# A change to a kernel

A Trainium2 kernel in raw Bass. Each change is traced through the code before it is run; then its result is given, and at the end why.

## The inputs

From the reference program:

~~~python
kernel_name = 'mk_macaron_d1_jaxref_r8_8325b7'
~~~

The reference program's inputs, by name, type and shape:

~~~text
L0_attn_x: float32 [32, 256, 128]
L0_attn_A_log: float32 [128, 16]
L0_attn_B_param: float32 [128, 16]
L0_attn_C_param: float32 [128, 16]
L0_attn_log_dt: float32 [128]
L0_attn_in_w: float32 [256, 128]
L0_attn_in_b: float32 [256]
L0_attn_out_w: float32 [128, 128]
L0_attn_out_b: float32 [128]
L0_attn_ln_g: float32 [128]
L0_attn_ln_b: float32 [128]
L0_ffn_gamma_x: float32 [128]
L0_ffn_gamma_slot: float32 [128]
L0_ffn_slot_embeds: float32 [8, 64, 128]
L0_ffn_w1: float32 [128, 512]
L0_ffn_w2: float32 [512, 128]
~~~

## The kernel

This version passes the check below. Parts that the changes do not touch are left out, as marked.

~~~python
import math
from contextlib import ExitStack
import concourse.bass as bass
from concourse import mybir
F32 = mybir.dt.float32
F32R = mybir.dt.float32r
F16 = mybir.dt.float16
BF16 = mybir.dt.bfloat16
ALU = mybir.AluOpType
ACT = mybir.ActivationFunctionType
AX = mybir.AxisListType.X
P = 128
LN_EPS = 1e-5
RMS_EPS = 1e-12
LOG_A_MIN = math.log(1e-8)
# ... lines 16 to 21 stand in the diff
    TT = SEQ // P
    NT = NB * TT
    NS = A_log.shape[1]
    SLOTS = slot_embeds.shape[0] * slot_embeds.shape[1]
    ST = SLOTS // P
    HID = w1.shape[1]
    HT = HID // P
    assert D == P and TT == 2 and ST == 4 and HT == 4 and NB % 2 == 0
    CH = 8
    NCH = D // CH
    RING = 6
    LAG0 = SEQ // 2 - 1
    KP = 384
# ... lines 35 to 38 left out
    resp_dram = nc.dram_tensor("resp_dram", [D, 2, KP], F16, kind="Internal")
    ctx = ExitStack()
    with ctx:
        def sb(name, shape, dt=F32, where=ctx):
            return where.enter_context(nc.sbuf_tensor(name, shape, dt))
        def psum(name, shape):
            return ctx.enter_context(nc.psum_tensor(name, shape, F32))
        def sem(name):
            return ctx.enter_context(nc.semaphore(name))
# ... lines 48 to 53 left out
        w2s = sb("w2s", [P, HT, D])
        seh = sb("seh", [P, SLOTS], F32R)
        sel = sb("sel", [P, SLOTS], F32R)
        inT = sb("inT", [P, 2 * D])
        binh = sb("binh", [P, 2 * D], F32R)
        oneh = sb("oneh", [P, P], F32R)
        outT = sb("outT", [P, D])
        obias = sb("obias", [P, D])
        respp = sb("respp", [P, 2, KP], F16)
        mean_var = sb("mean_var", [P, 2, TT, 2])
        floor_var = sb("floor_var", [P, 2, TT])
        scale_x = sb("scale_x", [P, 2, TT])
# ... lines 66 to 72 stand in the diff
        mhalf = sb("mhalf", [P, ST])
        bn6 = sb("bn6", [P, 2, 6])
        bnm = sb("bnm", [P, 2, 6])
        u = sb("u", [P, D, 2, 2 * NB], F16)
        z = sb("z", [P, 2, NB, D])
        xm = sb("xm", [P, TT, D])
        xc = sb("xc", [P, TT, D])
        mT = sb("mT", [P, 2 * SEQ])
        upd = sb("upd", [P, TT, D])
        sig = sb("sig", [P, TT, D])
        rsig = sb("rsig", [P, TT, D])
        xn = sb("xn", [P, 2, TT, D + 1], F32)
        xTh = sb("xTh", [P, 2, SEQ], F32R)
# ... lines 86 to 97 stand in the diff
        nrowmax = sb("nrowmax", [P, TT], F32)
        rowsum = sb("rowsum", [P, 2, TT], F32)
        rrow = sb("rrow", [P, TT], F32)
        hrrow = sb("hrrow", [P, 2, TT], F32)
        rslot = sb("rslot", [P, 2, 2], F32)
        setup = ExitStack()
        raw_w1 = sb("raw_w1", [P, HID], F32, setup)
        raw_se = sb("raw_se", [P, ST, D], F32, setup)
        raw_in = sb("raw_in", [P, 2, D], F32, setup)
        raw_out = sb("raw_out", [P, D], F32, setup)
        gslot = sb("gslot", [P, D], F32, setup)
        gxrow = sb("gxrow", [P, D], F32, setup)
        grow = sb("grow", [P, D], F32, setup)
        brow = sb("brow", [P, D], F32, setup)
        gxcol = sb("gxcol", [P, 1], F32, setup)
        inb = sb("inb", [P, 2], F32, setup)
        Alog = sb("Alog", [P, NS], F32, setup)
# ... lines 115 to 120 stand in the diff
        sef = sb("sef", [P, ST], F32, setup)
        se_n = sb("se_n", [P, ST, D], F32, setup)
        w1g = sb("w1g", [P, HID], F32, setup)
        lags = sb("lags", [P, SEQ], F32, setup)
        half = sb("half", [P, NS], F32, setup)
        powers = sb("powers", [P, NS, SEQ], F32, setup)
        resp = sb("resp", [P, SEQ], F32, setup)
# ... lines 128 to 143 left out
        oscale = sb("oscale", [P, 1], F32, setup)
        brep = sb("brep", [P, 2 * D], F32, setup)
        setup.close()
        toep = sb("toep", [P, RING, CH, 2, SEQ], F16)
        res, resb, yg, updc = xc, xm, mT[:, SEQ:].rearrange("p (h d) -> p h d", h=TT), sig
        bankL = psum("bankL", [P, TT, SLOTS])
        bankT = psum("bankT", [P, 2, 512])
        bankH = psum("bankH", [P, 2, 512])
        bankM = psum("bankM", [P, 2, 512])
# ... lines 153 to 165 stand in the diff
        resp_out = sem("resp_out")
        toep_s = [sem(f"toep{c}") for c in range(RING)]
        bn_s, mv_s, var_s, scale_s = (sem(n) for n in ("bn_s", "mv_s", "var_s", "scale_s"))
        mbn_s, mag_s, mvar_s = (sem(n) for n in ("mbn_s", "mag_s", "mvar_s"))
        xn_s, xT_ps, xTh_s, xT_s = (sem(n) for n in ("xn_s", "xT_ps", "xTh_s", "xT_s"))
        LT_ps, L_ps, Ld_ps = (sem(n) for n in ("LT_ps", "L_ps", "Ld_ps"))
        cmax_s, ncmax_s, rmax_s, nrmax_s = (sem(n) for n in ("cmax_s", "ncmax_s", "rmax_s", "nrmax_s"))
        Ec_s, Ed_s, EcT_ps, EcT_s = (sem(n) for n in ("Ec_s", "Ed_s", "EcT_ps", "EcT_s"))
        rrow_s, hrrow_s = sem("rrow_s"), sem("hrrow_s")
        slots_ps, rslot_s, slots_s = (sem(n) for n in ("slots_ps", "rslot_s", "slots_s"))
        sT_ps, sTh_s, sT_s = (sem(n) for n in ("sT_ps", "sTh_s", "sT_s"))
        h_ps, gelu_s, proc_ps, proc_s = (sem(n) for n in ("h_ps", "gelu_s", "proc_ps", "proc_s"))
        out_ps, x_s = sem("out_ps"), sem("x_s")
        mscale_s, xc_s, xm_s, mT_ps, mT_s = (sem(n) for n in ("mscale_s", "xc_s", "xm_s", "mT_ps", "mT_s"))
        uz_ps, e_s, zc_s, uh_s, u_s = (sem(n) for n in ("uz_ps", "e_s", "zc_s", "uh_s", "u_s"))
        e1_s, sig_s, z_s = (sem(n) for n in ("e1_s", "sig_s", "z_s"))
        conv_ps, y_s = sem("conv_ps"), sem("y_s")
        yg_s, ygT_ps, ygT_s, o_ps = (sem(n) for n in ("yg_s", "ygT_ps", "ygT_s", "o_ps"))
        rc_s, res_s, resb_s, upd_s, updc_s, mixed = (sem(n) for n in ("rc_s", "res_s", "resb_s", "upd_s", "updc_s", "mixed"))
        stored = sem("stored")
# ... lines 186 to 196 left out
        def i_is(i, n):
            return type(i) is int and i == n
# ... lines 199 to 212 left out
        u32 = u[:, :, :, :].rearrange("p c s n -> p (c s n)").bitcast(F32).rearrange("p (c n) -> p c n", n=2 * NB)
# ... lines 214 to 218 left out
        def conv_rounds(eng, chunk):
# ... lines 220 to 222 left out
            for s in range(NCH - CONV_ROUNDS * RING):
                chunk(CONV_ROUNDS * RING + s, s, CONV_ROUNDS)
        @block.sync
        def _(sp):
            sp.dma_start(raw_se[:, :, :], slot_embeds.rearrange("e t d -> (e t) d")
                         .rearrange("(s p) d -> p s d", p=P)).then_inc(w_se, 16)
            for c in range(XCH):
                sp.dma_start(x[:, c * XB * TT:(c + 1) * XB * TT, :],
# ... lines 231 to 237 stand in the diff
            sp.wait_ge(mix_set, 1)
            for c in range(NCH):
                s = c % RING
                if c >= RING:
                    sp.wait_ge(conv_ps, c - RING + 1)
                for part in range(2):
                    src = bass.AP(resp_dram, c * CH * 2 * KP + part * KP,
                                  [[1, P], [2 * KP, CH], [1, SEQ]])
                    sp.dma_start(toep[:, s, :, part, :], src).then_inc(toep_s[s], 16)
            with sp.Fori(0, NB // 2, 1) as j:
                sp.wait_ge(x_s, j * 2 + (NB + 2))
                sp.dma_start(out_dram[:, bass.ds(j * 4, 4), :], x[:, bass.ds(j * 4, 4), :]).then_inc(stored, 16)
            sp.wait_ge(stored, 16 * (NB // 2))
        @block.gpsimd
        def _(pool):
# ... lines 253 to 263 left out
            pool.memset(mhalf[:, :], -0.5).then_inc(consts, 1)
            pool.memset(half[:, :], 0.5).then_inc(consts, 1)
            pool.memset(mone[:, :], -1.0).then_inc(consts, 1)
            pool.wait_ge(consts, 10)
            count = [0]
            def link(ins):
                count[0] += 1
                ins.then_inc(pool_seq, 1)
                pool.wait_ge(pool_seq, count[0])
            pool.wait_ge(se_floor, 1)
            pool.tensor_tensor(sef[:, :], ms[:, :], mhalf[:, :], ALU.pow).then_inc(se_scale, 1)
# ... lines 275 to 278 left out
            def gains():
# ... lines 280 to 289 left out
                pool.tensor_scalar(cb[:, :], cb[:, :], rcbs[:, 0:1], None, ALU.mult).then_inc(cbs_s, 1)
# ... lines 291 to 302 left out
            def response_parts():
                pool.memset(respp[:, :, 0:LAG0], 0.0).then_inc(resp_s, 1)
                pool.memset(respp[:, :, LAG0 + SEQ:KP], 0.0).then_inc(resp_s, 1)
                pool.tensor_copy(respp[:, 0, LAG0:LAG0 + SEQ], resp[:, :]).then_inc(resp_s, 1)
                pool.wait_ge(resp_s, 3)
                pool.tensor_tensor(respp[:, 1, LAG0:LAG0 + SEQ], resp[:, :], respp[:, 0, LAG0:LAG0 + SEQ],
                                   ALU.subtract).then_inc(resp_s, 1)
            def centred(dst, b, done, value):
                t = b * TT
                pool.tensor_tensor(dst, tile(t, TT), nmean[:, bass.ds(t, TT)].unsqueeze(2).to_broadcast([P, TT, D]),
                                   ALU.add).then_inc(done, 1)
                pool.wait_ge(done, value)
# ... lines 315 to 319 left out
            def body1(i, par, has):
                if has(-2):
                    pool.wait_ge(mscale_s, i - 1)
                    if has(-3):
                        pool.wait_ge(mT_ps, i - 2)
                    centred(xc[:, :, :], i - 2, xc_s, i - 1)
                    pool.tensor_tensor(xm[:, :, :], xc[:, :, :], mix_scale[:, par, :].unsqueeze(2).to_broadcast([P, TT, D]),
                                       ALU.mult).then_inc(xm_s, 1)
# ... lines 328 to 340 stand in the diff
                    if i_is(i, q):
# ... lines 342 to 380 stand in the diff
            act.wait_ge(w_ssm, 64)
            act.activation(expA[:, :], Alog[:, :], ACT.Exp).then_inc(ssm_exp, 1)
# ... lines 383 to 388 stand in the diff
                act.activation(powers[:, n, :], lags[:, :], ACT.Exp, scale=logA[:, n:n + 1]).then_inc(powers_s, 1)
            def second_half(base, i):
                act.wait_ge(sT_ps, i + (base + 1))
                act.activation(sTh[:, :], bankM[:, 0, :], ACT.Copy).then_inc(sTh_s, 1)
                for k in range(HT):
                    act.wait_ge(h_ps, i * HT + (base * HT + k + 1))
                    act.activation(hT[:, k, :], h_bank(k), ACT.Gelu).then_inc(gelu_s, 1)
            def combine_weights(base, i, nxt):
                act.wait_ge(nrmax_s, i + (base + 2))
# ... lines 398 to 406 stand in the diff
                if has(1):
                    combine_weights(0, i, 1 - par)
# ... lines 409 to 416 stand in the diff
                    act.activation(u_part(0, i - 2), uz[:, :, 0, :], ACT.Copy).then_inc(uh_s, 1)
                    if has(-3):
                        act.wait_ge(e1_s, i - 2)
                    act.activation(sig[:, :, :], uz[:, :, 1, :], ACT.Exp, scale=-1.0).then_inc(e_s, 1)
                    act.activation(z[:, :, bass.ds(i - 2, 1), :].rearrange("p h o c -> p h (o c)"), uz[:, :, 1, :],
                                   ACT.Copy).then_inc(zc_s, 1)
            def body2(i, par, has):
                if has(0):
                    second_half(NB, i)
                if has(1):
                    combine_weights(NB, i, 1 - par)
# ... lines 428 to 435 stand in the diff
                act.wait_ge(conv_ps, c + 1)
                act.activation(y_of(c * CH, CH), conv_bank(s), ACT.Copy).then_inc(y_s, 1)
            conv_rounds(act, take_y)
            steps(act, body2, **FFN2)
        @block.vector
        def _(dve):
            count = [0]
            def link(ins):
                count[0] += 1
                ins.then_inc(dve_seq, 1)
# ... lines 446 to 452 stand in the diff
            dve.wait_ge(se_sum, 1)
            dve.tensor_scalar(ms[:, :], ss[:, :], 1.0 / D, RMS_EPS * RMS_EPS / D, ALU.mult, ALU.max).then_inc(se_floor, 1)
            def slots_scale():
                dve.wait_ge(se_row, 1)
                dve.wait_ge(se_scale, 1)
                for s in range(ST):
                    e = dve.tensor_scalar(se_n[:, s, :], se_n[:, s, :], sef[:, s:s + 1], None, ALU.mult)
                e.then_inc(se_row, 1)
            def slots_parts():
                dve.wait_ge(seT_ps, 1)
                link(dve.tensor_copy(seh[:, :], bankH[:, 0, :]))
                dve.tensor_tensor(sel[:, :], bankH[:, 0, :], seh[:, :].bitcast(F32), ALU.subtract).then_inc(se_s, 1)
            def w1_parts():
                dve.wait_ge(w_w1, 32)
                dve.wait_ge(w1h_s, 1)
                link(dve.tensor_scalar(w1g[:, :], raw_w1[:, :], gxcol[:, 0:1], None, ALU.mult))
                dve.tensor_tensor(w1l[:, :], w1g[:, :], w1h[:, :].bitcast(F32), ALU.subtract).then_inc(w1_s, 1)
            def in_rows():
                dve.wait_ge(w_io, 112)
                link(dve.tensor_tensor(inw[:, :, :], raw_in[:, :, :],
                                       brow[:, :].unsqueeze(1).to_broadcast([P, 2, D]), ALU.mult))
                link(dve.reduce_sum(bias[:, :], inw[:, :, :], AX))
                link(dve.tensor_tensor(bias[:, :], bias[:, :], inb[:, :], ALU.add))
                link(dve.tensor_tensor(inw[:, :, :], raw_in[:, :, :],
                                       grow[:, :].unsqueeze(1).to_broadcast([P, 2, D]), ALU.mult))
                link(dve.tensor_tensor(insq[:, 0, :], inw[:, 0, :], inw[:, 0, :], ALU.mult))
                link(dve.reduce_sum(n2[:, :], insq[:, 0, :], AX))
                dve.tensor_scalar(n2[:, :], n2[:, :], float(D) * 1.01, 1e-30, ALU.mult, ALU.max).then_inc(n2_s, 1)
            def in_scale():
                dve.wait_ge(n2_s, 1)
                dve.wait_ge(nrm_s, 1)
                link(dve.tensor_scalar(nbias[:, :], bias[:, 0:1], -1.0, None, ALU.mult))
                link(dve.tensor_tensor(nbias[:, :], bias[:, 0:1], nbias[:, :], ALU.max))
                link(dve.scalar_tensor_tensor(out=ubound[:, :], in0=n2[:, :], scalar=nrm[:, 0:1], in1=nbias[:, :],
                                              op0=ALU.mult, op1=ALU.add))
                link(dve.tensor_scalar(ubound[:, :], ubound[:, :], 1.0 / HALF, None, ALU.mult))
                link(dve.reciprocal(rub[:, :], ubound[:, :]))
                link(dve.tensor_scalar(inw[:, 0, :], inw[:, 0, :], rub[:, 0:1], None, ALU.mult))
                link(dve.tensor_scalar(bias[:, 0:1], bias[:, 0:1], rub[:, 0:1], None, ALU.mult))
                dve.wait_ge(cbs_s, 1)
# ... lines 493 to 508 stand in the diff
                if has(0):
                    dve.wait_ge(sTh_s, i + (base + 1))
                    dve.tensor_tensor(sTl[:, :], bankM[:, 0, :], sTh[:, :].bitcast(F32), ALU.subtract).then_inc(sT_s, 1)
                if has(1):
                    if first and has(-1):
                        dve.wait_ge(x_s, i)
                    if not first and has(3):
                        dve.wait_ge(mixed, i + 4)
                    dve.wait_ge(LT_ps, i + (base + 2))
                    dve.reduce_max(colmax[:, :], LT, AX).then_inc(cmax_s, 1)
                    dve.wait_ge(L_ps, i + (base + 2))
                    dve.reduce_max(rowmax[:, :], bankL[:, :, :], AX).then_inc(rmax_s, 1)
                    dve.wait_ge(rmax_s, i + (base + 2))
                    dve.tensor_scalar(nrowmax[:, :], rowmax[:, :], -1.0, None, ALU.mult).then_inc(nrmax_s, 1)
                    dve.wait_ge(cmax_s, i + (base + 2))
                    dve.tensor_scalar(ncolmax[:, :], colmax[:, :], -1.0, None, ALU.mult).then_inc(ncmax_s, 1)
# ... lines 525 to 528 left out
                if first and i_is(i, -2):
                    slots_scale()
                if has(2):
                    dve.wait_ge(xT_ps, i + (base + 3))
                    dve.tensor_copy(xTh[:, par, :], bankM[:, 1, 0:SEQ]).then_inc(xTh_s, 1)
                    dve.wait_ge(xTh_s, i + (base + 3))
                    dve.tensor_tensor(xTl[:, par, :], bankM[:, 1, 0:SEQ], xTh[:, par, :].bitcast(F32),
                                      ALU.subtract).then_inc(xT_s, 1)
# ... lines 537 to 548 stand in the diff
                    if first and i_is(i, 2):
                        for c in range((i + 3) // XB + 1, XCH):
                            dve.wait_ge(x_in_s[c], 16)
                    for t in range(TT):
                        e = dve.bn_stats(bn6[:, t, :], tile((i + 3) * TT + t).rearrange("p o d -> p (o d)"))
                    e.then_inc(bn_s, 1)
                again = first and has(-1)
                if again:
# ... lines 557 to 578 stand in the diff
                    e.then_inc(mv_s, 1)
                if again:
                    for t in range(TT):
# ... lines 582 to 589 stand in the diff
                                      LN_EPS * RMS_EPS * RMS_EPS / D, None, ALU.max).then_inc(var_s, 1)
                if again:
                    dve.wait_ge(mag_s, i)
                    dve.tensor_scalar(mix_var[:, 0, nxt, :], new_mv[:, :, 1], 1.0 + LN_EPS, LN_EPS * LN_EPS,
                                      ALU.mult, ALU.add)
                    dve.tensor_scalar(mix_var[:, 1, nxt, :], new_mv[:, :, 1], LN_EPS, None, ALU.add).then_inc(mvar_s, 1)
                    dve.tensor_scalar(nmean[:, bass.ds((i - 1) * TT, TT)], new_mv[:, :, 0], -1.0, None, ALU.mult)\
# ... lines 597 to 599 left out
                if first and has(-2):
                    uz = bankM[:, 0, :].rearrange("p (h r c) -> p h r c", h=2, r=2)
                    dve.wait_ge(uh_s, i - 1)
                    dve.wait_ge(zc_s, i - 1)
                    dve.tensor_tensor(u_part(1, i - 2), uz[:, :, 0, :], u_part(0, i - 2), ALU.subtract).then_inc(u_s, 1)
                if not first and has(4):
                    dve.wait_ge(resb_s, i + 5)
                    dve.wait_ge(o_ps, i + 5)
                    dve.tensor_tensor(upd[:, :, :], bankM[:, 0, 0:SEQ].rearrange("p (h d) -> p h d", h=2),
                                      resb[:, :, :], ALU.add).then_inc(upd_s, 1)
                    dve.wait_ge(upd_s, i + 5)
                    dve.tensor_scalar(updc[:, :, :], upd[:, :, :], CLIP, -CLIP, ALU.min, ALU.max).then_inc(updc_s, 1)
# ... lines 612 to 621 stand in the diff
                    dve.tensor_tensor(slots_n[:, :, :].rearrange("p (a s) d -> p a s d", a=2), slot_ps[:, :, :, 0:D],
                                      rslot[:, :, :].unsqueeze(3).to_broadcast([P, 2, 2, D]), ALU.mult)\
                       .then_inc(slots_s, 1)
                if has(3):
                    dve.wait_ge(scale_s, i + (base + 4))
                    for t in range(TT):
                        e = dve.tensor_scalar(xn[:, nxt, t, 0:D].unsqueeze(1), tile((i + 3) * TT + t),
                                              mean_var[:, nxt, t, 0:1], scale_x[:, nxt, t:t + 1],
                                              ALU.subtract, ALU.mult)
                    e.then_inc(xn_s, 1)
                if has(0):
                    dve.wait_ge(hrrow_s, i + (base + 1))
                    dve.wait_ge(out_ps, i + (base + 1))
                    for t in range(TT):
                        n = i * TT + t
                        e = dve.scalar_tensor_tensor(out=tile(n), in0=bankM[:, 1, t * D:(t + 1) * D].unsqueeze(1),
# ... lines 638 to 663 stand in the diff
                for r in range(2):
                    pe.transpose(bankM[:, 0, r * D:(r + 1) * D], inw[:, r, :], ident[:, :])
                    pe.matmul(bankH[:, 0, r * D:(r + 1) * D], bias[:, r:r + 1].to_broadcast([P, P]), ident[:, :],
                              start=True, stop=True)
                pe.transpose(bankM[:, 0, 2 * D:3 * D], raw_out[:, :], ident[:, :]).then_inc(inT_ps, 1)
            def ffn_body(base, i, par, has):
                first = base == 0
                nxt = 1 - par
                side = has(-2) if first else has(4)
                n_side = i - 1 if first else i + 5
                if has(1):
                    pe.wait_ge(xT_s, i + (base + 2))
                    if first and i_is(i, -1):
                        pe.wait_ge(se_s, 1)
                    if has(0):
                        pe.wait_ge(EcT_s, i + (base + 1))
                    for s in range(ST):
                        e = pe.matmul(LT[:, s, :], seh[:, s * P:(s + 1) * P], xTh[:, nxt, :], start=True, stop=True)
# ... lines 682 to 689 stand in the diff
                        pe.wait_ge(upd_s, min(i + 4, NB) if type(i) is int else i + 4)
                    for s in range(ST):
                        e = pe.transpose(bankM[:, 0, s * P:(s + 1) * P], slots_n[:, s, :], ident[:, :])
                    e.then_inc(sT_ps, 1)
                if has(1):
                    for t in range(TT):
                        e = split3(pe, bankL[:, t, :], xTh[:, nxt, t * P:(t + 1) * P], xTl[:, nxt, t * P:(t + 1) * P],
                                   seh[:, :], sel[:, :])
                    e.then_inc(L_ps, 1)
                if has(2):
# ... lines 700 to 704 left out
                    for t in range(TT):
                        e = pe.transpose(bankM[:, 1, t * P:(t + 1) * P], xn[:, par, t, 0:D], ident[:, :])
                    e.then_inc(xT_ps, 1)
                if first and i_is(i, -2):
                    set_up_slots()
                if has(0):
# ... lines 711 to 717 stand in the diff
                        split3(pe, h_bank(k), w1h[:, k * P:(k + 1) * P], w1l[:, k * P:(k + 1) * P],
                               sTh[:, :], sTl[:, :]).then_inc(h_ps, 1)
                    for k in range(2):
                        pe.wait_ge(gelu_s, i * HT + (base * HT + 2 + k))
                        project(k)
                if side:
                    if has(0):
                        pe.wait_ge(gelu_s, i * HT + (base * HT + HT))
# ... lines 726 to 731 left out
                    else:
                        pe.wait_ge(yg_s, n_side)
                        for t in range(TT):
                            e = pe.transpose(bankH[:, 0, t * P:(t + 1) * P], yg[:, t, :], ident[:, :])
                        e.then_inc(ygT_ps, 1)
                if has(0):
                    pe.wait_ge(gelu_s, i * HT + (base * HT + HT))
                    project(2)
                    project(3).then_inc(proc_ps, 1)
                if has(1):
                    pe.wait_ge(Ec_s, i * TT + ((base + 2) * TT))
                    pe.wait_ge(ncmax_s, i + (base + 2))
                    for t in range(TT):
                        for s in range(ST):
                            e = pe.matmul(bankL[:, t, s * P:(s + 1) * P], ncolmax[:, s:s + 1].to_broadcast([P, P]),
                                          identb[:, :], start=False, stop=True, skip_group_check=True)
                    e.then_inc(Ld_ps, 1)
                    for s in range(ST):
                        for t in range(TT):
                            e = pe.transpose(LT[:, s, t * P:(t + 1) * P], E_c[:, t, s * P:(s + 1) * P], ident[:, :])
                    e.then_inc(EcT_ps, 1)
                if first and i_is(i, 1):
# ... lines 754 to 759 stand in the diff
                        dst = bankM[:, 0, t * 2 * D:(t + 1) * 2 * D]
                        pe.matmul(dst, oneh[:, :], binh[:, :], start=True, stop=False, skip_group_check=True)
                        pe.matmul(dst[:, 0:D], mT[:, SEQ + t * P:SEQ + (t + 1) * P], inT[:, 0:D],
                                  start=False, stop=True, skip_group_check=True)
                        e = pe.matmul(dst[:, D:2 * D], mT[:, t * P:(t + 1) * P], inT[:, D:2 * D],
                                      start=False, stop=True, skip_group_check=True)
                    e.then_inc(uz_ps, 1)
                if side and not first:
                    pe.wait_ge(ygT_s, n_side)
                    if not has(0) and has(3):
                        pe.wait_ge(upd_s, i + 4)
                    for t in range(TT):
                        e = pe.matmul(bankM[:, 0, t * D:(t + 1) * D], mT[:, t * P:(t + 1) * P], outT[:, :],
                                      start=True, stop=True)
                    e.then_inc(o_ps, 1)
                if has(0):
                    pe.wait_ge(proc_s, i + (base + 1))
                    if has(2):
                        pe.wait_ge(xT_s, i + (base + 3))
# ... lines 779 to 786 stand in the diff
                        for t in range(TT):
                            e = pe.matmul(slot_ps[:, s // 2, s % 2, 0:D + 1], E_d[:, t, s * P:(s + 1) * P],
                                          xn[:, nxt, t, :], start=(t == 0), stop=(t == TT - 1))
                    e.then_inc(slots_ps, 1)
                if has(0):
                    combine(par, 1).then_inc(out_ps, 1)
# ... lines 793 to 799 left out
            pe.wait_ge(u_s, NB)
            pe.wait_ge(x_s, NB)
            def convolve(g, s, j):
                pe.wait_ge(toep_s[s], j * 32 + 32)
                pe.wait_ge(y_s, g + 1)
                for c in range(CH):
                    dst = conv_bank(s)[:, c, :]
# ... lines 807 to 838 left out
~~~

## The check

Each version is built for the chip and then run in the instruction-level simulator with its race detector on. The run must end, and the outputs must be finite and agree with the reference within bounds. A version can fail by a data race, a semaphore race, a deadlock, NaN or inf, wrong values, a read of memory that it has not written, or a refusal by the build. The simulator fills memory that was never written with NaN and refuses most reads of bytes that still belong to an earlier tile. The race detector takes semaphore waits and drains, with what follows from them, as order. Queue order serves between TensorE's matmuls and transposes, except in the row-tile case below; on another engine it does not order a compute instruction's write after an earlier compute instruction's read, whatever the distance. It also counts as data races, when nothing orders them, two engines on one PSUM bank and 32-partition quadrant, reads included; two matmuls from different row tiles of one tiling mode into one bank and quadrant; and two Pool instructions in which different Q7 cores both read or both write the same 16 partitions, the cores being counted from each operand's start partition. A wait on an engine's compute instruction covers its earlier compute instructions. Most reads of SBUF or PSUM bytes last written under another tensor's name are refused, padding included.

## Change 1, to the kernel above

~~~diff
--- before.py
+++ after.py
@@ -16,6 +16,7 @@
 DT_MIN, DT_MAX = 1e-4, 1.0
 CLIP = 10.0
 HALF = 4096.0
+WIDE = 32768.0
 def macaron_kernel(nc, x_in, A_log, B_param, C_param, log_dt, in_w, in_b, out_w, out_b,
                    ln_g, ln_b, gamma_x, gamma_slot, slot_embeds, w1, w2, out):
     NB, SEQ, D = x_in.shape
@@ -66,7 +67,6 @@
         new_mv = sb("new_mv", [P, TT, 2])
         mix_var = sb("mix_var", [P, 2, 2, TT])
         mix_scale = sb("mix_scale", [P, 2, TT])
-        mone = sb("mone", [P, 1])
         res2 = sb("res2", [P, TT, D])
         nmean = sb("nmean", [P, NT])
         rstd = sb("rstd", [P, NT])
@@ -86,12 +86,15 @@
         xTl = sb("xTl", [P, 2, SEQ], F32R)
         E_c = sb("E_c", [P, TT, SLOTS], F32)
         E_d = sb("E_d", [P, TT, SLOTS], F32)
-        E_cT = sb("E_cT", [P, 2, ST, SEQ], F32)
+        E_cTh = sb("E_cTh", [P, 2, ST, SEQ], F16)
+        E_cTl = sb("E_cTl", [P, 2, ST, SEQ], F16)
         slots_n = sb("slots_n", [P, ST, D], F32)
         sTh = sb("sTh", [P, SLOTS], F32R)
         sTl = sb("sTl", [P, SLOTS], F32R)
         hT = sb("hT", [P, HT, SLOTS], F32)
-        proc = sb("proc", [P, ST, D], F32)
+        proch = sb("proch", [P, ST, D], F16)
+        procl = sb("procl", [P, ST, D], F16)
+        cscale = sb("cscale", [P, 1])
         colmax = sb("colmax", [P, ST], F32)
         ncolmax = sb("ncolmax", [P, ST], BF16)
         rowmax = sb("rowmax", [P, TT], F32)
@@ -115,6 +118,16 @@
         Bp = sb("Bp", [P, NS], F32, setup)
         Cp = sb("Cp", [P, NS], F32, setup)
         ldt = sb("ldt", [P, 1], F32, setup)
+        mone = sb("mone", [P, 1], F32, setup)
+        raw_w2 = sb("raw_w2", [P, HT, D], F32, setup)
+        w1sq = sb("w1sq", [P, HID], F32, setup)
+        w2sq = sb("w2sq", [P, HT, D], F32, setup)
+        w1sum = sb("w1sum", [P, 1], F32, setup)
+        ones = sb("ones", [P, P], F32, setup)
+        w2max = sb("w2max", [P, 1], F32, setup)
+        b2 = sb("b2", [P, 1], F32, setup)
+        rb = sb("rb", [P, 1], F32, setup)
+        bscale = sb("bscale", [P, 1], F32, setup)
         sq = sb("sq", [P, ST, D], F32, setup)
         ss = sb("ss", [P, ST], F32, setup)
         ms = sb("ms", [P, ST], F32, setup)
@@ -153,13 +166,15 @@
         LT = bankT[:, :, :].rearrange("p a (s t) -> p (a s) t", t=SEQ)
         SC = 130
         slot_ps = bankH[:, :, 0:2 * SC].rearrange("p a (s c) -> p a s c", c=SC)
-        w_se, w_w1, w_w2, w_ssm, w_io = (sem(n) for n in ("w_se", "w_w1", "w_w2", "w_ssm", "w_io"))
+        w_se, w_g, w_w1, w_w2, w_ssm, w_io = (sem(n) for n in ("w_se", "w_g", "w_w1", "w_w2", "w_ssm", "w_io"))
         x_in_s = [sem(f"x_in{c}") for c in range(XCH)]
         consts = sem("consts")
         dve_seq = sem("dve_seq")
         pool_seq = sem("pool_seq")
         se_sum, se_floor, se_scale, se_row = (sem(n) for n in ("se_sum", "se_floor", "se_scale", "se_row"))
         seT_ps, se_s, w1h_s, w1_s = (sem(n) for n in ("seT_ps", "se_s", "w1h_s", "w1_s"))
+        wsum_s, bound_ps, b2_s, rb_s, w2_s = (sem(n) for n in ("wsum_s", "bound_ps", "b2_s", "rb_s", "w2_s"))
+        bias_s, ones_s, rstd_s, EcTh_s, proch_s = (sem(n) for n in ("bias_s", "ones_s", "rstd_s", "EcTh_s", "proch_s"))
         n2_s, nrm_s, in_row, inT_ps, mix_set = (sem(n) for n in ("n2_s", "nrm_s", "in_row", "inT_ps", "mix_set"))
         ssm_exp, logA_s, powers_s, cbs_s = (sem(n) for n in ("ssm_exp", "logA_s", "powers_s", "cbs_s"))
         resp_s = sem("resp_s")
@@ -231,7 +246,19 @@
                              x_dram[:, c * XB * TT:(c + 1) * XB * TT, :]).then_inc(x_in_s[c], 16)
                 if c == 0:
                     sp.dma_start(raw_w1[:, :], w1).then_inc(w_w1, 16)
-                    sp.dma_start(w2s[:, :, :], w2.rearrange("(k p) d -> p k d", p=P)).then_inc(w_w2, 16)
+                    for dst, src in ((Alog, A_log), (Bp, B_param), (Cp, C_param)):
+                        sp.dma_start(dst[:, :], src).then_inc(w_ssm, 16)
+                    sp.dma_start(ldt[:, :], log_dt.rearrange("(d o) -> d o", o=1)).then_inc(w_ssm, 16)
+                    sp.dma_start(raw_w2[:, :, :], w2.rearrange("(k p) d -> p k d", p=P)).then_inc(w_w2, 16)
+                if c == 1:
+                    sp.dma_start(raw_in[:, :, :], in_w.rearrange("(r p) d -> p r d", p=P)).then_inc(w_io, 16)
+                    for r in range(2):
+                        sp.dma_start(inb[:, r:r + 1], in_b[r * P:(r + 1) * P].rearrange("(p o) -> p o", o=1))\
+                          .then_inc(w_io, 16)
+                    sp.dma_start(grow[:, :], ln_g.partition_broadcast(P)).then_inc(w_io, 16)
+                    sp.dma_start(brow[:, :], ln_b.partition_broadcast(P)).then_inc(w_io, 16)
+                    sp.dma_start(raw_out[:, :], out_w).then_inc(w_io, 16)
+                    sp.dma_start(obias[:, :], out_b.partition_broadcast(P)).then_inc(w_io, 16)
             sp.wait_ge(resp_s, 4)
             sp.dma_start(resp_dram[:, :, :], respp[:, :, :]).then_inc(resp_out, 16)
             sp.wait_ge(resp_out, 16)
@@ -328,13 +355,16 @@
                 ffn_scale(0, i, par, has)
                 if has(-1):
                     pool.wait_ge(mvar_s, 2 * i)
-                    pool.tensor_tensor(rstd[:, bass.ds((i - 1) * TT, TT)], mix_var[:, 1, 1 - par, :], mhalf[:, 0:TT],
-                                       ALU.pow)
                     pool.tensor_tensor(mix_scale[:, 1 - par, :], mix_var[:, 0, 1 - par, :], mhalf[:, 0:TT],
                                        ALU.pow).then_inc(mscale_s, 1)
+                    pool.tensor_tensor(rstd[:, bass.ds((i - 1) * TT, TT)], mix_var[:, 1, 1 - par, :], mhalf[:, 0:TT],
+                                       ALU.pow).then_inc(rstd_s, 1)
                 if i_is(i, -2):
                     gains()
                 if i_is(i, -1):
+                    pool.wait_ge(b2_s, 1)
+                    pool.tensor_tensor(rb[:, :], b2[:, :], mhalf[:, 0:1], ALU.pow).then_inc(rb_s, 1)
+                if i_is(i, 0):
                     pool.wait_ge(n2_s, 1)
                     pool.tensor_tensor(nrm[:, :], n2[:, :], mhalf[:, 0:1], ALU.pow).then_inc(nrm_s, 1)
                 for q in range(2):
@@ -342,39 +372,42 @@
                         response(q)
                 if i_is(i, 2):
                     response_parts()
+            def residual(i, has):
+                c = i + 4
+                if has(3):
+                    pool.wait_ge(upd_s, c)
+                centred(res[:, :, :], c, rc_s, i + 5)
+                pool.tensor_tensor(res2[:, :, :], res[:, :, :],
+                                   rstd[:, bass.ds(c * TT, TT)].unsqueeze(2).to_broadcast([P, TT, D]),
+                                   ALU.mult).then_inc(res_s, 1)
+                pool.wait_ge(res_s, i + 5)
+                pool.tensor_tensor(resb[:, :, :], res2[:, :, :], obias[:, :].unsqueeze(1).to_broadcast([P, TT, D]),
+                                   ALU.add).then_inc(resb_s, 1)
             def body2(i, par, has):
+                if i_is(i, -4):
+                    residual(i, has)
+                    pool.wait_ge(z_s, NB)
+                    pool.wait_ge(y_s, NCH + RING)
                 if has(4):
-                    c = i + 4
                     if has(3):
-                        pool.wait_ge(upd_s, c)
-                    centred(res[:, :, :], c, rc_s, i + 5)
-                    pool.tensor_tensor(res2[:, :, :], res[:, :, :],
-                                       rstd[:, bass.ds(c * TT, TT)].unsqueeze(2).to_broadcast([P, TT, D]),
-                                       ALU.mult).then_inc(res_s, 1)
-                    pool.wait_ge(res_s, i + 5)
-                    pool.tensor_tensor(resb[:, :, :], res2[:, :, :], obias[:, :].unsqueeze(1).to_broadcast([P, TT, D]),
-                                       ALU.add).then_inc(resb_s, 1)
+                        pool.wait_ge(ygT_ps, i + 4)
+                    y = u32[:, :, :].rearrange("p c (h b) -> p h c b", h=2)[:, :, :, bass.ds(i + 4, 1)]
+                    pool.tensor_tensor(yg[:, :, :], y.rearrange("p h c o -> p h (c o)"),
+                                       z[:, :, bass.ds(i + 4, 1), :].rearrange("p h o c -> p h (o c)"),
+                                       ALU.mult).then_inc(yg_s, 1)
+                    if not i_is(i, -4):
+                        residual(i, has)
                 ffn_scale(NB, i, par, has)
             steps(pool, body1, **FFN1)
             pool.wait_ge(mT_ps, NB)
-            pool.wait_ge(mscale_s, NB)
+            pool.wait_ge(rstd_s, NB)
             steps(pool, body2, **FFN2)
         @block.scalar
         def _(act):
-            act.dma_start(gslot[:, :], gamma_slot.partition_broadcast(P)).then_inc(w_se, 16)
-            act.dma_start(gxrow[:, :], gamma_x.partition_broadcast(P)).then_inc(w_se, 16)
+            act.dma_start(gslot[:, :], gamma_slot.partition_broadcast(P)).then_inc(w_g, 16)
+            act.dma_start(gxrow[:, :], gamma_x.partition_broadcast(P)).then_inc(w_g, 16)
             act.dma_start(gxcol[:, :], gamma_x.rearrange("(d o) -> d o", o=1)).then_inc(w_w1, 16)
-            for dst, src in ((Alog, A_log), (Bp, B_param), (Cp, C_param)):
-                act.dma_start(dst[:, :], src).then_inc(w_ssm, 16)
-            act.dma_start(ldt[:, :], log_dt.rearrange("(d o) -> d o", o=1)).then_inc(w_ssm, 16)
-            act.dma_start(raw_in[:, :, :], in_w.rearrange("(r p) d -> p r d", p=P)).then_inc(w_io, 16)
-            for r in range(2):
-                act.dma_start(inb[:, r:r + 1], in_b[r * P:(r + 1) * P].rearrange("(p o) -> p o", o=1)).then_inc(w_io, 16)
-            act.dma_start(raw_out[:, :], out_w).then_inc(w_io, 16)
-            act.dma_start(obias[:, :], out_b.partition_broadcast(P)).then_inc(w_io, 16)
-            act.dma_start(grow[:, :], ln_g.partition_broadcast(P)).then_inc(w_io, 16)
-            act.dma_start(brow[:, :], ln_b.partition_broadcast(P)).then_inc(w_io, 16)
-            act.wait_ge(w_se, 48)
+            act.wait_ge(w_se, 16)
             for s in range(ST):
                 e = act.activation(sq[:, s, :], raw_se[:, s, :], ACT.Square, accum_out=ss[:, s:s + 1])
             e.then_inc(se_sum, 1)
@@ -383,6 +416,10 @@
             act.activation(expdt[:, :], ldt[:, :], ACT.Exp).then_inc(ssm_exp, 1)
             act.wait_ge(w_w1, 32)
             act.activation(w1h[:, :], raw_w1[:, :], ACT.Copy, scale=gxcol[:, 0:1]).then_inc(w1h_s, 1)
+            act.activation(w1sq[:, :], raw_w1[:, :], ACT.Square, scale=gxcol[:, 0:1], accum_out=w1sum[:, :])\
+               .then_inc(wsum_s, 1)
+            act.wait_ge(w_w2, 16)
+            act.activation(w2sq[:, :, :], raw_w2[:, :, :], ACT.Square).then_inc(wsum_s, 1)
             act.wait_ge(logA_s, 1)
             act.wait_ge(consts, 7)
             for n in range(NS):
@@ -398,9 +435,16 @@
                 for t in range(TT):
                     act.activation(E_c[:, t, :], bankL[:, t, :], ACT.Exp, bias=nrowmax[:, t:t + 1],
                                    accum_out=rowsum[:, nxt, t:t + 1]).then_inc(Ec_s, 1)
-            def dispatch_weights(base, i):
-                act.wait_ge(Ld_ps, i + (base + 2))
-                act.activation(E_d[:, :, :], bankL[:, :, :], ACT.Exp).then_inc(Ed_s, 1)
+            def parts(base, i, nxt, has):
+                if has(0):
+                    act.wait_ge(proc_ps, i + (base + 1))
+                    act.activation(proch[:, :, :].rearrange("p s d -> p (s d)"), bankH[:, 1, :], ACT.Copy)\
+                       .then_inc(proch_s, 1)
+                if has(1):
+                    act.wait_ge(Ld_ps, i + (base + 2))
+                    act.activation(E_d[:, :, :], bankL[:, :, :], ACT.Exp).then_inc(Ed_s, 1)
+                    act.wait_ge(EcT_ps, i + (base + 2))
+                    act.activation(E_cTh[:, nxt, :, :], LT, ACT.Copy, scale=HALF).then_inc(EcTh_s, 1)
             def body1(i, par, has):
                 if has(0):
                     second_half(0, i)
@@ -409,8 +453,7 @@
                 if has(-2):
                     act.wait_ge(mT_ps, i - 1)
                     act.activation(mT[:, :], bankH[:, 0, :], ACT.Copy).then_inc(mT_s, 1)
-                if has(1):
-                    dispatch_weights(0, i)
+                parts(0, i, 1 - par, has)
                 if has(-2):
                     uz = bankM[:, 0, :].rearrange("p (h r c) -> p h r c", h=2, r=2)
                     act.wait_ge(uz_ps, i - 1)
@@ -428,8 +471,7 @@
                 if has(4):
                     act.wait_ge(ygT_ps, i + 5)
                     act.activation(mT[:, 0:SEQ], bankH[:, 0, 0:SEQ], ACT.Copy).then_inc(ygT_s, 1)
-                if has(1):
-                    dispatch_weights(NB, i)
+                parts(NB, i, 1 - par, has)
             steps(act, body1, **FFN1)
             act.sem_inc(y_s, RING)
             def take_y(c, s, j):
@@ -446,7 +488,13 @@
                 dve.wait_ge(dve_seq, count[0])
             for h in range(2):
                 e = dve.memset(xn[:, h, :, D:D + 1], 1.0)
-            dve.wait_ge(w_se, 48)
+            dve.memset(ones[:, :], 1.0).then_inc(ones_s, 1)
+            link(dve.memset(brep[:, 0:P], 0.0))
+            link(dve.memset(brep[0:1, 0:P], 1.0))
+            link(dve.memset(brep[64:65, 0:P], 1.0))
+            dve.tensor_copy(oneh[:, :], brep[:, 0:P]).then_inc(ones_s, 1)
+            dve.wait_ge(w_g, 32)
+            dve.wait_ge(w_se, 16)
             link(dve.tensor_tensor(gslot[:, :], gslot[:, :], gxrow[:, :], ALU.mult))
             dve.tensor_tensor(se_n[:, :, :], raw_se[:, :, :],
                               gslot[:, :].unsqueeze(1).to_broadcast([P, ST, D]), ALU.mult).then_inc(se_row, 1)
@@ -493,16 +541,33 @@
                 dve.tensor_scalar(oscale[:, :], ubound[:, :], cbs[:, 0:1], None, ALU.mult).then_inc(in_row, 1)
             def in_parts():
                 dve.wait_ge(inT_ps, 1)
-                link(dve.tensor_copy(inT[:, :], bankM[:, 0, 0:2 * D]))
-                link(dve.tensor_scalar(outT[:, :], bankM[:, 0, 2 * D:3 * D], oscale[:, 0:1], None, ALU.mult))
                 link(dve.tensor_copy(brep[:, :], bankH[:, 0, 0:2 * D]))
+                dve.tensor_copy(inT[:, :], bankM[:, 0, 0:2 * D])
+                dve.tensor_scalar(outT[:, :], bankM[:, 0, 2 * D:3 * D], oscale[:, 0:1], None, ALU.mult)\
+                   .then_inc(bias_s, 1)
+            def bias_parts():
                 link(dve.tensor_copy(binh[:, :], brep[:, :]))
                 link(dve.tensor_tensor(brep[:, :], brep[:, :], binh[:, :].bitcast(F32), ALU.subtract))
-                link(dve.tensor_copy(binh[64:P, :], brep[64:P, :]))
-                link(dve.memset(brep[:, 0:P], 0.0))
-                link(dve.memset(brep[0:1, 0:P], 1.0))
-                link(dve.memset(brep[64:65, 0:P], 1.0))
-                dve.tensor_copy(oneh[:, :], brep[:, 0:P]).then_inc(mix_set, 1)
+                dve.tensor_copy(binh[64:P, :], brep[64:P, :]).then_inc(mix_set, 1)
+            def proc_bound():
+                dve.wait_ge(bound_ps, 1)
+                link(dve.reduce_max(w2max[:, :], bankH[:, 1, 0:D], AX))
+                link(dve.tensor_tensor(b2[:, :], w2max[:, :], bankH[:, 1, D:D + 1], ALU.mult))
+                dve.tensor_scalar(b2[:, :], b2[:, :], D * 1.01 / (WIDE * WIDE), 1e-30, ALU.mult, ALU.max)\
+                   .then_inc(b2_s, 1)
+            def w2_scale():
+                dve.wait_ge(rb_s, 1)
+                dve.wait_ge(w_w2, 16)
+                dve.tensor_scalar(w2s[:, :, :], raw_w2[:, :, :], rb[:, 0:1], None, ALU.mult).then_inc(w2_s, 1)
+                link(dve.reciprocal(bscale[:, :], rb[:, :]))
+                link(dve.tensor_scalar(cscale[:, :], bscale[:, :], 0.5 / HALF, None, ALU.mult))
+            def silu_z(i):
+                z_b = z[:, :, bass.ds(i - 3, 1), :].rearrange("p h o c -> p h (o c)")
+                dve.wait_ge(e1_s, i - 2)
+                dve.reciprocal(rsig[:, :, :], upd[:, :, :]).then_inc(sig_s, 1)
+                dve.wait_ge(sig_s, i - 2)
+                dve.wait_ge(zc_s, i - 2)
+                dve.tensor_tensor(z_b, z_b, rsig[:, :, :], ALU.mult).then_inc(z_s, 1)
             def ffn_body(base, i, par, has):
                 first = base == 0
                 nxt = 1 - par
@@ -537,12 +602,8 @@
                 if first and i_is(i, -2):
                     slots_parts()
                 if first and i_is(i, -1):
+                    proc_bound()
                     w1_parts()
-                if not first and has(4):
-                    y = u32[:, :, :].rearrange("p c (h b) -> p h c b", h=2)[:, :, :, bass.ds(i + 4, 1)]
-                    dve.tensor_tensor(yg[:, :, :], y.rearrange("p h c o -> p h (c o)"),
-                                      z[:, :, bass.ds(i + 4, 1), :].rearrange("p h o c -> p h (o c)"),
-                                      ALU.mult).then_inc(yg_s, 1)
                 if has(3):
                     if first and type(i) is int and (i + 3) % XB == 0:
                         dve.wait_ge(x_in_s[(i + 3) // XB], 16)
@@ -557,22 +618,26 @@
                     for t in range(TT):
                         e = dve.bn_stats(bnm[:, t, :], tile((i - 1) * TT + t).rearrange("p o d -> p (o d)"))
                     e.then_inc(mbn_s, 1)
+                if first and i_is(i, 0):
+                    in_rows()
+                if first and i_is(i, 1):
+                    in_scale()
+                if first and i_is(i, 2):
+                    bias_parts()
+                draining = type(i) is int and i >= NB
                 if first and has(-3):
-                    z_b = z[:, :, bass.ds(i - 3, 1), :].rearrange("p h o c -> p h (o c)")
                     dve.wait_ge(e_s, i - 2)
                     dve.tensor_scalar(upd[:, :, :], sig[:, :, :], 1.0, None, ALU.add).then_inc(e1_s, 1)
-                    dve.wait_ge(e1_s, i - 2)
-                    dve.reciprocal(rsig[:, :, :], upd[:, :, :]).then_inc(sig_s, 1)
-                    dve.wait_ge(sig_s, i - 2)
-                    dve.wait_ge(zc_s, i - 2)
-                    dve.tensor_tensor(z_b, z_b, rsig[:, :, :], ALU.mult).then_inc(z_s, 1)
+                    if not draining:
+                        silu_z(i)
                 if has(3):
                     dve.wait_ge(bn_s, i + (base + 4))
                 if again:
                     dve.wait_ge(mbn_s, i)
                 if has(0):
-                    dve.wait_ge(proc_ps, i + (base + 1))
-                    dve.tensor_copy(proc[:, :, :].rearrange("p s d -> p (s d)"), bankH[:, 1, :]).then_inc(proc_s, 1)
+                    dve.wait_ge(proch_s, i + (base + 1))
+                    dve.tensor_tensor(procl[:, :, :].rearrange("p s d -> p (s d)"), bankH[:, 1, :],
+                                      proch[:, :, :].rearrange("p s d -> p (s d)"), ALU.subtract).then_inc(proc_s, 1)
                 if has(3):
                     for t in range(TT):
                         e = dve.bn_aggr(mean_var[:, nxt, t, :], bn6[:, t, :])
@@ -582,8 +647,9 @@
                         e = dve.bn_aggr(new_mv[:, t, :], bnm[:, t, :])
                     e.then_inc(mag_s, 1)
                 if has(1):
-                    dve.wait_ge(EcT_ps, i + (base + 2))
-                    dve.tensor_copy(E_cT[:, nxt, :, :], LT).then_inc(EcT_s, 1)
+                    dve.wait_ge(EcTh_s, i + (base + 2))
+                    dve.scalar_tensor_tensor(out=E_cTl[:, nxt, :, :], in0=LT, scalar=HALF, in1=E_cTh[:, nxt, :, :],
+                                             op0=ALU.mult, op1=ALU.subtract).then_inc(EcT_s, 1)
                 if has(3):
                     dve.wait_ge(mv_s, i + (base + 4))
                     dve.tensor_scalar(floor_var[:, nxt, :], mean_var[:, nxt, :, 1],
@@ -612,10 +678,12 @@
                     dve.wait_ge(updc_s, i + 5)
                     dve.tensor_tensor(tile((i + 4) * TT, TT), tile((i + 4) * TT, TT), updc[:, :, :], ALU.add)\
                        .then_inc(mixed, 1)
+                if first and i_is(i, -1):
+                    w2_scale()
                 if has(1):
                     dve.reciprocal(rrow[:, :], rowsum[:, nxt, :]).then_inc(rrow_s, 1)
                     dve.wait_ge(rrow_s, i + (base + 2))
-                    dve.tensor_scalar(hrrow[:, nxt, :], rrow[:, :], 0.5, None, ALU.mult).then_inc(hrrow_s, 1)
+                    dve.tensor_scalar(hrrow[:, nxt, :], rrow[:, :], cscale[:, 0:1], None, ALU.mult).then_inc(hrrow_s, 1)
                     dve.wait_ge(slots_ps, i + (base + 2))
                     dve.reciprocal(rslot[:, :, :], slot_ps[:, :, :, D]).then_inc(rslot_s, 1)
                     dve.wait_ge(rslot_s, i + (base + 2))
@@ -638,26 +706,30 @@
                                                      scalar=hrrow[:, par, t:t + 1], in1=tile(n),
                                                      op0=ALU.mult, op1=ALU.add)
                     e.then_inc(x_s, 1)
-                if first and i_is(i, -1):
-                    in_rows()
-                if first and i_is(i, 0):
-                    in_scale()
+                if first and has(-3) and draining:
+                    silu_z(i)
             steps(dve, lambda i, par, has: ffn_body(0, i, par, has), **FFN1)
-            dve.wait_ge(z_s, NB)
-            dve.wait_ge(y_s, NCH + RING)
             steps(dve, lambda i, par, has: ffn_body(NB, i, par, has), **FFN2)
         @block.tensor
         def _(pe):
             def combine(par, t):
+                dst = bankM[:, 1, t * D:(t + 1) * D]
                 for s in range(ST):
-                    e = pe.matmul(bankM[:, 1, t * D:(t + 1) * D], E_cT[:, par, s, t * P:(t + 1) * P], proc[:, s, :],
-                                  start=(s == 0), stop=(s == ST - 1))
+                    eh, el = (m[:, par, s, t * P:(t + 1) * P] for m in (E_cTh, E_cTl))
+                    pe.matmul(dst, eh, proch[:, s, :], start=(s == 0), stop=False)
+                    pe.matmul(dst, eh, procl[:, s, :], start=False, stop=False)
+                    e = pe.matmul(dst, el, proch[:, s, :], start=False, stop=(s == ST - 1))
                 return e
             def set_up_slots():
                 pe.wait_ge(se_row, 2)
                 for s in range(ST):
                     e = pe.transpose(bankH[:, 0, s * P:(s + 1) * P], se_n[:, s, :], ident[:, :])
                 e.then_inc(seT_ps, 1)
+                pe.wait_ge(ones_s, 1)
+                pe.wait_ge(wsum_s, 2)
+                for k in range(HT):
+                    pe.matmul(bankH[:, 1, 0:D], ones[:, :], w2sq[:, k, :], start=(k == 0), stop=(k == HT - 1))
+                pe.matmul(bankH[:, 1, D:D + 1], ones[:, :], w1sum[:, :], start=True, stop=True).then_inc(bound_ps, 1)
             def set_up_mixer():
                 pe.wait_ge(in_row, 1)
                 pe.wait_ge(w_io, 112)
@@ -682,8 +754,6 @@
                     e.then_inc(LT_ps, 1)
                 if has(0):
                     pe.wait_ge(slots_s, i + (base + 1))
-                    if first and i_is(i, 2):
-                        pe.wait_ge(mix_set, 1)
                     if first and has(-3):
                         pe.wait_ge(u_s, i - 2)
                     if not first:
@@ -711,7 +781,7 @@
                     pe.wait_ge(sT_s, i + (base + 1))
                     if first and i_is(i, 0):
                         pe.wait_ge(w1_s, 1)
-                        pe.wait_ge(w_w2, 16)
+                        pe.wait_ge(w2_s, 1)
                     for k in range(HT):
                         if k == 3:
                             pe.wait_ge(gelu_s, i * HT + (base * HT + 1))
@@ -754,6 +824,9 @@
                     set_up_mixer()
                 if side and first:
                     pe.wait_ge(mT_s, n_side)
+                    if i_is(i, 2):
+                        pe.wait_ge(mix_set, 1)
+                        pe.wait_ge(ones_s, 2)
                     if not has(0):
                         pe.wait_ge(u_s, i - 2)
                     for t in range(TT):
@@ -779,8 +852,10 @@
                     combine(par, 0)
                 if has(1):
                     pe.wait_ge(Ed_s, i + (base + 2))
+                    if first and i_is(i, -1):
+                        pe.wait_ge(b2_s, 1)
                     if first and i_is(i, 1):
-                        pe.wait_ge(mix_set, 1)
+                        pe.wait_ge(bias_s, 1)
                     if side:
                         pe.wait_ge(mT_s if first else ygT_s, n_side)
                     for s in range(ST):
~~~

### Trace

1. Hunks in order.
- A constant `WIDE`. `mone` moves to the setup stack.
- `E_cT` becomes F16 `E_cTh`/`E_cTl`, `proc` becomes F16 `proch`/`procl`, and `cscale` is new.
- Setup gains `raw_w2`, `w1sq`, `w2sq`, `w1sum`, `ones`, `w2max`, `b2`, `rb`, `bscale`. There are eleven new semaphores.
- SP takes over the `w_ssm` and `w_io` loads and fills `raw_w2` instead of `w2s`.
- Pool: `rstd` goes after `mix_scale`, `rb` is added, `nrm` moves to i=0, and `yg` moves here from DVE.
- ACT: `w1sq`, `w2sq`, and `parts` (`proch`, `E_d`, `E_cTh`).
- DVE: `oneh` is built early; `bias_parts`, `proc_bound`, `w2_scale`, `silu_z` are new; `procl` and `E_cTl` replace the copies; two waits before FFN2 go.
- PE: a three-term `combine`, bound matmuls into bankH bank 1, and moved waits.

2. Load counts. `w_io`: `raw_in` 1, `inb` 2, `grow`, `brow`, `raw_out`, `obias` make 7, so 112, as waited. `w_ssm` is 4 loads, 64. `w_w1` is 16+16. `w_se` 48 splits into 16 and `w_g` 32, and the DVE takes both. The `w_io` loads hang on `c == 1`, so XCH must be at least 2; XCH is in omitted lines, and the chunk loop `range((i + 3) // XB + 1, XCH)` suggests several chunks.

3. Space. `E_cT` took 2·4·256·4 = 8192 bytes, and the two F16 tensors take 4096 each. `proc` 2048 becomes 1024+1024. Setup grows by about 6.7 KB under a region that `toep` (6·8·2·256·2 = 49152) reuses. The full total cannot be formed.

4. Does anyone read setup bytes after `toep` overwrites them? SP waits `resp_s` 4, `resp_out` and `mix_set` 1. `mix_set` now comes from the last DVE instruction of `bias_parts` at i=2, which itself reads `brep`. `ones`, `w2sq`, `w1sum` are read by PE before `bound_ps`, on which DVE waited. `raw_w2`, `rb`, `bscale` are read by DVE at i=-1. `raw_out` and `bias` are covered by `inT_ps`. Pool's reads of `mone` and `b2` precede `response_parts`, so `resp_s` covers them. None outlives the waits.

5. The bound chain, i=-2 and -1. PE `set_up_slots` waits `ones_s` 1 and `wsum_s` 2; ACT issues both sums after DMA waits alone and before its `logA_s` wait. PE writes bankH bank 1 columns 0:128, finishes that group, then column 128 with `start=True`. The Trainium skill's PSUM page says `first_mm` clears bits, not data, so the finished sum survives. DVE `proc_bound` waits `bound_ps`; its product has one PSUM input, so it is legal. PE reuses bank 1 for `slot_ps` at i=-1 only after `pe.wait_ge(b2_s, 1)`, which follows those reads.

6. Deadlock at i=-1? Pool runs `ffn_scale` (`var_s` from DVE step -1, after `proc_bound`), then waits `b2_s` and posts `rb_s`. DVE asks `rb_s` in `w2_scale`, after `var_s`. No cycle. `cscale` is linked before `hrrow` reads it a few lines later. `w2_s` is posted at -1, and PE needs it at i=0 before `project`.

7. Mixer setup. `in_rows` at i=0 posts `n2_s`; Pool at i=0 posts `nrm_s`; `in_scale` at i=1 posts `in_row`; PE `set_up_mixer` at i=1 waits it. The call of `in_parts` is in left-out lines; PE needs `bias_s` before the step 1 slot matmuls, and DVE waits `slots_ps` later, so a site between `mvar_s` and there would fit. `bias_s` ends all three PSUM reads. `bias_parts` at i=2 precedes DVE's `proch_s` wait, and PE first reads `binh`/`oneh` behind `mix_set` 1 and `ones_s` 2. `oneh` has ones on rows 0 and 64; `binh` holds the high part on rows 0–63 and the remainder on 64–127, so the bias sums right. The overwrite of `brep` after the unlinked `oneh` copy is ordered by the later link on `gslot`, which covers earlier DVE work.

8. The proc path. `proc_ps` → ACT reads bankH bank 1 → `proch_s` → DVE reads it → `proc_s` → PE overwrites. The two readers never overlap in the bank. `proch` is rewritten for item i after `proc_ps`, which PE posts after `combine` of i-1; DVE's earlier `proch` read is behind the `proc_s` that PE took.

9. The E path. PE transposes into LT; ACT waits `EcT_ps` i+1 more, DVE waits `EcTh_s`, PE's next LT write waits `EcT_s`. With parity: at i=5, ACT writes half 0 for item 6, last read by `combine` for item 4 at step 4, before step 5's `EcT_ps`. At i=NB-1 PE has no `EcT_s` wait of its own, but `proc_s` from DVE is later than `E_cTl` of step NB-2. Ordered. Operand types in `combine` are all F16, and groups t=0 and t=1 run one after the other.

10. Values. Slot rows appear to be convex mixes of normalised rows, norm about √128 if the unseen scale is var^-0.5; |proc| is at most √128·‖w1g‖F·column norm. `b2` is that squared over 32768², so scaled proc stays under 65504. `E·4096` is at most 4096. `hrrow` carries 0.5/(HALF·rb), undoing both. The dropped low·low term is about 2^-22. Finite and accurate.

11. Swapped `rstd`: `mscale_s` no longer covers the `mix_var[:,1]` read. Can DVE overwrite it two steps later unordered? Mid-loop, `scale_s` of the next step comes from later Pool work. In the tail there is no `scale_s`: DVE writes at NB what Pool read at NB-2. At NB-1 Pool issues `xm` after that pow; PE transposes it after `xm_s`, before `out_ps` of NB-1, which DVE takes. That orders the write, resting on PE's `xm_s` wait, which is not printed. Pool's own read of `rstd` has `rstd_s` NB.

12. Moved `yg`. Pool at i=-4 waits `z_s` NB and `y_s` NCH+RING, so z, the conv output and the mT half are settled: ACT's y copies follow convolution, which follows PE's uz reads. From i=-3 on, `ygT_ps` i+4 guards overwriting `yg`. At i=0, `yg` needs PE step -1 and `residual` needs `upd_s` 4 from DVE step -1; neither needs the current step. DVE dropped its two waits, yet its first FFN2 work waits `resb_s` and `o_ps`, and PE reached that through `yg_s`. `upd` and `sig` reads were closed by `sig_s` and `e1_s`.

13. `silu_z` in draining steps (i≥NB): nothing writes `upd` between `e1_s` and it. `rsig` reuse at NB+1 comes after the wait on e1 of NB+1, which covers the previous z product.

14. No fault follows from the printed lines. The riskiest new access is Pool's `yg` write over the mT half, closed by `pool.wait_ge(y_s, NCH + RING)` and `pool.wait_ge(ygT_ps, i + 4)`; next is `mix_var`, closed through `out_ps`. What remains open is the omitted XCH and the unseen call sites. The forecast is that the version passes.

Verdict before the run: it passes the check (chance of passing: 80 in 100).

### Result

The version passed the check.

## Why change 1 passed

A near version read memory that it had not written, or went out of bounds:

~~~text
RuntimeError: Attempt to read data for sbuf tensor cscale (id: 54) accessed memory that's uninitialized
~~~

From that version to this one:

~~~diff
--- before.py
+++ after.py
@@ -564,6 +564,4 @@
             def silu_z(i):
                 z_b = z[:, :, bass.ds(i - 3, 1), :].rearrange("p h o c -> p h (o c)")
-                dve.wait_ge(e_s, i - 2)
-                dve.tensor_scalar(upd[:, :, :], sig[:, :, :], 1.0, None, ALU.add).then_inc(e1_s, 1)
                 dve.wait_ge(e1_s, i - 2)
                 dve.reciprocal(rsig[:, :, :], upd[:, :, :]).then_inc(sig_s, 1)
@@ -622,5 +620,4 @@
                     e.then_inc(mbn_s, 1)
                 if first and i_is(i, 0):
-                    w2_scale()
                     in_rows()
                 if first and i_is(i, 1):
@@ -629,6 +626,9 @@
                     bias_parts()
                 draining = type(i) is int and i >= NB
-                if first and has(-3) and not draining:
-                    silu_z(i)
+                if first and has(-3):
+                    dve.wait_ge(e_s, i - 2)
+                    dve.tensor_scalar(upd[:, :, :], sig[:, :, :], 1.0, None, ALU.add).then_inc(e1_s, 1)
+                    if not draining:
+                        silu_z(i)
                 if has(3):
                     dve.wait_ge(bn_s, i + (base + 4))
@@ -679,4 +679,6 @@
                     dve.tensor_tensor(tile((i + 4) * TT, TT), tile((i + 4) * TT, TT), updc[:, :, :], ALU.add)\
                        .then_inc(mixed, 1)
+                if first and i_is(i, -1):
+                    w2_scale()
                 if has(1):
                     dve.reciprocal(rrow[:, :], rowsum[:, nxt, :]).then_inc(rrow_s, 1)
~~~

The near version broke at `cscale`. In this change `hrrow` stops multiplying by the constant 0.5 and reads `cscale[:, 0:1]` in DVE's `has(1)` block. That block already runs at i=-1, where i+1 is item 0. The only writer of `cscale` is the last line of `w2_scale`.

In this version `if first and i_is(i, -1): w2_scale()` stands directly before that block. The write goes through `link`, which makes DVE wait on `dve_seq` before the read. `w2_scale` waits for `rb_s`. Pool posts that at i=-1 after `b2_s`, which `proc_bound` posts earlier in the same DVE step, so the early call can be served.

The near version called `w2_scale()` at i=0, beside `in_rows()`. At i=-1 DVE therefore read a tensor that nothing had written, and the message names exactly that: `cscale` uninitialized. The deciding rule is the check's: most reads of memory never written are refused, this DVE read of `cscale` among them. PE's `pe.wait_ge(w2_s, 1)` at i=0 guards only `w2s`, whose first use comes later; it cannot protect a DVE read one step earlier. The `silu_z` lines of that diff do not touch `cscale`. They close a separate cycle that the near run stopped too early to reach: at i=NB DVE would have waited for `zc_s` before posting the `e1_s` that ACT takes before it posts `zc_s`.

On a chip. No chip run of this version is shown, and a pass in the simulator leaves that open.

The trace in hindsight. Step 6 decided the near fault's place: it put `w2_scale` at i=-1, found `rb_s` reachable there, and noted that "`cscale` is linked before `hrrow` reads it a few lines later". The recounted sizes (8192, 4096, 49152 bytes), the eleven semaphores and the seven `w_io` loads agree.

Among the steps resting on left-out lines: 2 (XCH), 6 (`ffn_scale` and its `var_s` wait), 7 (the call of `in_parts`), 10 (the unseen scale of the normalised rows) and 11 (PE's `xm_s` wait). The pass settles these for this simulator run. The closing step ranked `yg` and `mix_var` as riskiest, though the near run broke at `cscale`.

To carry over. When a constant in a software-pipelined loop becomes a tensor computed during setup, find the first trip that reads it, prologue trips included, and check that the writer is called before that line on that trip.
